# A change to a kernel

A Trainium2 kernel in raw Bass. Each change is traced through the code before it is run; then its result is given, and at the end why.

## The inputs

From the reference program:

~~~python
kernel_name = 'mk_prb_d1_jaxref_r8_3a9162'
~~~

The reference program's inputs, by name, type and shape:

~~~text
L0_attn_x: float32 [8, 512, 128]
L0_attn_norm_w: float32 [128]
L0_attn_in_proj_w: float32 [512, 128]
L0_attn_conv_w: float32 [256, 1, 4]
L0_attn_conv_b: float32 [256]
L0_attn_x_proj_w: float32 [40, 256]
L0_attn_dt_proj_w: float32 [256, 8]
L0_attn_dt_proj_b: float32 [256]
L0_attn_A_log: float32 [256, 16]
L0_attn_D_param: float32 [256]
L0_attn_out_proj_w: float32 [128, 256]
L0_ffn_w_router: float32 [8, 128]
L0_ffn_w_gate: float32 [8, 128, 352]
L0_ffn_w_up: float32 [8, 128, 352]
L0_ffn_w_down: float32 [8, 352, 128]
~~~

## The kernel

This version passes the check below. Parts that the changes do not touch are left out, as marked.

~~~python
import numpy as np
import concourse.bass as bass
from concourse import mybir
from contextlib import ExitStack
FP32 = mybir.dt.float32
FP16 = mybir.dt.float16
ALU = mybir.AluOpType
ACT = mybir.ActivationFunctionType
AX = mybir.AxisListType
def build(nc, x, norm_w, w_in, conv_w, conv_b, x_proj, dt_proj, dt_b, a_log, d_par, w_out,
          w_router, w_gu, w_dn, ident, rank8, before, tri, lanes, lanes16, xn_rows, y_slots, b_rows, out):
    P = 128
    NB, T, H = 8, 512, 128
    HW = H + 2
    TT = T // P
    NT = NB * TT
    NH = 2
    C = NH * P
    S = 16
    K = conv_w.shape[0]
    R = dt_proj.shape[0]
    E, F = w_gu.shape[0], w_gu.shape[2] // 2
    NF = 3
    FS = F // NF
    FW = F - (NF - 1) * FS
    FN = [FS] * (NF - 1) + [FW]
    NJ = 72
    assert NJ * P >= 2 * NT * P + E * (P - 1)
    CH = 4
    NXS = 5
    NW = 4
# ... lines 32 to 34 left out
    RMS_EPS = float(np.finfo(np.float32).eps)
# ... lines 36 to 40 left out
    with ctx:
# ... lines 42 to 46 left out
        rank_sb = sb("rank_sb", [P, E])
# ... lines 48 to 59 left out
        wr_sb = sb("wr_sb", [P, E])
# ... lines 61 to 64 left out
        both = [sb(f"both{i}", [P, 2, NT]) for i in range(4)]
# ... lines 66 to 70 left out
        lanes_sb = sb("lanes_sb", [1, NJ])
        lanes16_sb = sb("lanes16_sb", [P, (P + NJ) * NG8 + NT], FP16)
        before_sb = sb("before_sb", [P, P])
        tri_sb = sb("tri_sb", [P, 2, NT * E + E])
        one_sb = sb("one_sb", [P, 1])
        totc = sb("totc", [P, 2])
        stat = sb("stat", [P, NT, 6])
        which = sb("which", [P, NJ])
# ... lines 79 to 84 left out
        sel = sb("sel", [P, NT, E])
        tiles = sb("tiles", [P, E])
        ends = [sb(f"ends{i}", [P, 2 * E]) for i in range(2)]
        base = sb("base", [P, E])
# ... lines 89 to 94 left out
        hi_val = [sb(f"hi_val{i}", [P, NJ, NG8], FP16) for i in range(NSLOT)]
        src = sb("src", [P, NJ], mybir.dt.int32)
        slot = sb("slot", [P, 2, NT], mybir.dt.int32)
        tsum = sb("tsum", [1, NJ])
        texp = sb("texp", [1, NJ], mybir.dt.int32)
# ... lines 100 to 134 left out
        part_of = lambda i: wgu_sb[i // 2][:, (i % 2) * NT * E:(i % 2 + 1) * NT * E].rearrange("p (n e) -> p n e", e=E)
        lg, key, oh1, oh2 = [part_of(i) for i in range(4)]
        rank = wgu_sb[2][:, 0:NT * E].rearrange("p (n e) -> p n e", e=E)
        count = wgu_sb[2][:, NT * E:NT * E + E]
        tkey = wgu_sb[0][0:1, 0:NJ * E].rearrange("p (j e) -> p j e", e=E)
        red4 = wgu_sb[1][:, 512:512 + NT * 4].rearrange("p (n e) -> p n e", e=4)
        red2 = wgu_sb[1][:, 640:640 + NT * 2].rearrange("p (n e) -> p n e", e=2)
        tred4 = wgu_sb[1][0:1, 0:NJ * 4].rearrange("p (j e) -> p j e", e=4)
        tred2 = wgu_sb[1][0:1, 288:288 + NJ * 2].rearrange("p (j e) -> p j e", e=2)
        lane128 = lanes16_sb[:, 0:P * NG8].rearrange("p (l n) -> p l n", n=NG8)
        lane72 = lanes16_sb[:, P * NG8:(P + NJ) * NG8].rearrange("p (l n) -> p l n", n=NG8)
        val = lanes16_sb[:, (P + NJ) * NG8:(P + NJ) * NG8 + NT]
# ... lines 147 to 151 left out
        second, wts = st_flat[:, 0:NJ], st_flat[:, NJ:2 * NJ]
        assert NH * C == T and K == TT
        bank = [ctx.enter_context(nc.psum_tensor(f"bank{i}", [P, 512], FP32)) for i in range(8)]
        DBU = bank[0:2]
        XD = bank[5]
        HT = [bank[2 + q][:, :].rearrange("p (a c) -> p a c", a=2) for q in range(2)]
        YB = bank[2:4]
        FB = bank[4:6]
        GB, UB = bank[6], bank[7]
        DAB2, DAB3 = (bank[0], bank[1]), (bank[0], bank[1], bank[5])
        XHB, LGB, MAP = bank[6], bank[7], bank[6]
        z_bank = lambda b: FB[0] if b else UB
        names = """in_taps in_first in_late in_rest sp_relu sp_one c_own0 c_own1 c_own2 c_own3 in_x0 in_x1 in_x2 in_x3 w_in0 w_in1 w_in2 w_in3 w_scaled ones rk_mm xs_in0 xs_in1
                   xs_in2 xs_in3 xs_in4 wt_set which_rdy wt_rdy xn_o0 xn_o1 xt_mm xt_rdy th_rdy ga_rdy hid_rdy dn_mm ys_rdy ys_out0 ys_out1 first0
                   first1 first2 first3 first4 first5 first6 first7 both0 both1 both2 both3 both4 both5 both6 both7 part_mm comb dbuT_a sp_corr a_ready stats_bn st rms_rt xn_w xh_w
                   xh_pe xhT_c lgmm oh_out rt top_rdy sel_rdy tot_mm tot_out rk_out slot_rdy texp_rdy lohi_rdy lo_rdy hi_set hi_rdy map_mm src_rdy
                   exp_rt x_pad acc_w g_mm u_mm bct_rdy dbu_p row_mm dbu_0 b_st b_in0 b_in1 c_in0 c_in1
                   br_mm dbu_rdy da_rdy h_rdy p_rdy acc_mm y_out dd_rdy xc_mm x_th x_half u_rdy v_mm
# ... lines 170 to 176 left out
        assert len(SLOTS) == NJ
# ... lines 178 to 239 left out
        def _(sp):
# ... lines 241 to 244 left out
            for dst, src_of in ((dtw_sb, dt_proj), (wr_sb[:, :], w_router), (xp_sb[:, :, :], x_proj),
                                (a_sb[:, :, :], a_log), (rank_sb[:, :], rank8), (before_sb[:, :], before), (tri_sb[:, :, :], tri),
                                (lanes_sb[:, :], lanes), (lanes16_sb[:, :], lanes16), (d_sb[:, :], d_par), (wo_sb[:, :, :], w_out)):
                sp.dma_start(dst, src_of).then_inc(s["in_rest"], 16)
            def rows_kept(i):
                sp.wait_ge(s["xn_w"], (i + 1) * NT // 2)
# ... lines 251 to 257 left out
            def weights(j):
                wait(sp, "dn_mm", j - NW + 1)
                i = j % NW
                e = sp.value_load(texp[0:1, bass.ds(j, 1)], min_val=0, max_val=E - 1)
# ... lines 262 to 268 left out
            def rows_in(b, c):
# ... lines 270 to 273 left out
                sp.dma_start(b_ring[c % 2], b_rows[bass.ds(b * 2 * S + c * CH, CH), :].rearrange("(a s) t -> a (s t)", a=1).to_broadcast([P, CH * T])).then_inc(s[f"b_in{c % 2}"], 16)
            def spread_rows(dst, row, n):
                src_of = b_rows[bass.ds(row, n), :].rearrange("(a s) t -> a (s t)", a=1).to_broadcast([P, n * T])
# ... lines 277 to 285 left out
            def step(b, k):
# ... lines 287 to 302 left out
                if j is not None:
                    store(j)
                    if j + NW < NJ:
# ... lines 306 to 322 left out
            sp.wait_ge(s["texp_rdy"], 1)
# ... lines 324 to 344 left out
        def correct(eng, ops, b, hf):
            eng.wait_ge(s["sp_corr"], b)
            eng.wait_ge(s["sp_sum"], 2 * b + hf + 1)
            ops.tensor_tensor(sp_m[:, hf, :], sp_m[:, hf, :], sp_e[:, hf, :], ALU.subtract).then_inc(s["sp_rem"], 1)
# ... lines 349 to 353 left out
        def softplus(eng, ops, b, q, halves=(0, 1)):
            eng.wait_ge(s["sp_ln"], b + 2)
            wait(eng, "da_rdy", 2 * S * (b - 1))
            if b == 1:
                eng.wait_ge(s["p_rdy"], 8)
            for hf in halves:
                eng.wait_ge(s["sp_rem"], 2 * b + hf + 1)
                ops.tensor_tensor(delta[q][:, hf, :], sp_d[:, hf, :], sp_m[:, hf, :], ALU.add).then_inc(s["delta_rdy"], 1)
        def input_scale(eng, ops, b, q, halves=(0, 1)):
            if b == 2:
                eng.wait_ge(s["dut_mm"], 2)
            for hf in halves:
                eng.wait_ge(s["delta_rdy"], 2 * b + hf + 1)
                ops.tensor_tensor(du[q][:, hf, :], delta[q][:, hf, :], u_sb[b % 3][:, hf, :], ALU.mult).then_inc(s["du_rdy"], 1)
        @block.scalar
        def _(act):
            for dst, src_of in ((win_sb[:, :], w_in), (nw_sb[:, :], norm_w), (id_sb[:, :], ident)):
                act.dma_start(dst, src_of).then_inc(s["in_first"], 16)
            for dst, src_of in ((cb_sb[:, :], conv_b), (dtb_sb[:, :], dt_b)):
                act.dma_start(dst, src_of).then_inc(s["in_late"], 16)
            def root(n, sl):
                act.wait_ge(s["st"], n)
                nc.scalar.activation(both[1][:, :, sl], both[0][:, :, sl], ACT.Sqrt).then_inc(s["rms_rt"], 1)
            def xh_out(b):
                act.wait_ge(s["xh_pe"], b + 1)
# ... lines 379 to 385 stand in the diff
            def spread_choices():
                act.wait_ge(s["top_rdy"], 1)
                nc.scalar.activation(p2[:, :], kk[:, :], ACT.Exp).then_inc(s["exp_rt"], 1)
            root(ST_ROOT, slice(0, TT))
            xh_out(0)
            def decay(n):
                b, k = n // S, n % S
                i = IN_SBUF.index(n)
                for hf in range(NH):
                    if i >= ND:
                        act.wait_ge(s["h_rdy"], 2 * IN_SBUF[i - ND] + hf + 1)
                    if k == 0:
                        act.wait_ge(s["delta_rdy"], 2 * b + hf + 1)
                    nc.scalar.activation(da_of(n)[:, hf, :], delta[b % 2][:, hf, :], ACT.Exp,
                                         scale=a_sb[:, hf, k:k + 1]).then_inc(s["da_rdy"], 1)
            def decay_bank(n, hf):
                b, k = n // S, n % S
                m = 2 * k + hf
                wait(act, "p_rdy", freed(b, m))
# ... lines 405 to 410 left out
            def scaled(n):
# ... lines 412 to 416 left out
                    act.wait_ge(s["dbu_rdy"], 2 * turned_before(n - 1))
                else:
                    act.wait_ge(s["h_rdy"], 2 * (n - 1))
                    if b:
                        act.wait_ge(s["dut_rdy"], 2 * (b - 4))
                for t in range(TT):
                    last = nc.scalar.activation(dbuT[k % 2][:, t, :], duT[:, t, :], ACT.Copy,
                                                scale=bc_sb[q][:, t, k:k + 1])
                last.then_inc(s["dbuT_a"], 1)
            def input_turned(i):
                if i == 1:
                    act.wait_ge(s["o_rdy"], 5)
                for c in range(2):
                    act.wait_ge(s["dut_mm"], 2 * i + c + 1)
                    at = bank[2 + c] if i == 0 else FB[1 - c]
                    nc.scalar.activation(duT[:, 2 * c:2 * c + 2, :], at[:, :].rearrange("p (a c) -> p a c", a=2),
                                         ACT.Copy).then_inc(s["dut_rdy"], 1)
            def step0(k):
                if k + 2 < S:
# ... lines 436 to 441 stand in the diff
                    decay_bank(S, 0)
                if k == 3:
                    half_tanh(1, 1)
                if b_turn(k) is not None:
                    xh_out(b_turn(k))
                if k == 6:
                    rows(1)
                if k in (7, 8):
                    magnitudes(1, k - 7)
                    vanishing(1, k - 7)
                if k == 8:
                    totals_out()
# ... lines 454 to 465 stand in the diff
                more = b < NB - 1
                if b < 6:
                    decay_bank(g, 1)
                elif b == 6:
                    if k == 0:
                        decay_bank(g, 1)
                        y_evac(b - 1)
                        input_turned(1)
                    if k + 1 < S and g + 1 not in BY_PE:
                        decay_bank(g + 1, 0)
                elif k == 0:
                    decay(g + 1)
                if k == 0 and b != 6:
                    y_evac(b - 1)
                if b == NB - 1 and k == TURNED + 2:
                    y_evac(b)
                if b == 7:
                    if k + 2 < S:
# ... lines 484 to 517 left out
            def early(b, k):
# ... lines 519 to 526 left out
                if k in (TANH0, 14) and b + 2 < NB:
                    half_tanh(b + 2, k // 14)
# ... lines 529 to 537 left out
            def z_gate(b, k):
# ... lines 539 to 542 left out
                if 0 < b < 6:
# ... lines 544 to 548 left out
                    nc.scalar.activation(du_t[:, hf, :], z_bank(b)[:, :], ACT.Copy)
# ... lines 550 to 553 left out
            def projected(b):
                act.wait_ge(s["o_mm"], b + 1)
                act.wait_ge(s["z_rdy"], 2 * b + 3)
                nc.scalar.activation(du_t[:, 1, :], FB[0][:, :], ACT.Copy).then_inc(s["o_ev"], 1)
            def y_evac(b):
                last = (b + 1) * S if b < NB - 1 else (NB - 1) * S + TURNED + 1
                for i in range(2):
                    wait(act, "acc_mm", 2 * last - 1 + i)
                    at = y_sb if b < NB - 1 else y_end
                    nc.scalar.activation(at[:, 2 * i:2 * i + 2, :], HT[i], ACT.Copy).then_inc(s["y_out"], 1)
            def slots_out(j):
                act.wait_ge(s["xt_mm"], j + 1)
                wait(act, "u_mm", j - 1)
                nc.scalar.activation(xT[j % 2][:, :], XD[:, 0:P], ACT.Copy).then_inc(s["xt_rdy"], 1)
# ... lines 568 to 576 left out
            def out_out(j):
# ... lines 578 to 580 left out
                nc.scalar.activation(ys[j % 2][:, :], XD[:, P:P + H], ACT.Copy, scale=wts[:, j:j + 1]).then_inc(s["ys_rdy"], 1)
            def silu(c, hf):
# ... lines 583 to 585 left out
                nc.scalar.activation(u_sb[c % 3][:, hf, :], FB[hf][:, :], ACT.Silu,
                                     bias=cb_sb[:, hf:hf + 1]).then_inc(s["u_rdy"], 1)
            def half_tanh(c, hf):
                act.wait_ge(s["xc_mm"], 2 * c + hf + 1)
                wait(act, "du_rdy", 2 * (c - 2))
                if c == 2:
                    act.wait_ge(s["p_rdy"], 16)
                at = u_sb[c % 3][:, hf, :]
                nc.scalar.activation(at, FB[0][:, :], ACT.Tanh, scale=0.5,
                                     bias=cbh_sb[:, hf:hf + 1]).then_inc(s["x_th"], 1)
                act.wait_ge(s["x_th"], 2 * (c - 1) + hf + 1)
                nc.scalar.activation(at, at, ACT.Identity, scale=0.5, bias=sign_sb[:, 2:3]).then_inc(s["x_half"], 1)
            def rows(c):
                act.wait_ge(s["br_mm"], c + 1)
                wait(act, "b_st", 16 * c)
                nc.scalar.activation(bct, FB[0][0:2 * S + R, :], ACT.Copy).then_inc(s["bct_rdy"], 1)
# ... lines 602 to 621 left out
            def columns(c):
                act.wait_ge(s["bc_mm"], 1 + max(c - 5, 0))
                nc.scalar.activation(bc_sb[c % 2][:, :, :], FB[c in (0, 6)][:, :].rearrange("p (t c) -> p t c", t=TT)[:, :, 0:2 * S],
                                     ACT.Copy).then_inc(s["bc_rdy"], 1)
# ... lines 626 to 639 left out
            nc.scalar.activation(cbh_sb[:, :], cb_sb[:, :], ACT.Copy, scale=0.5)
            act.wait_ge(s["a_ready"], 1)
            nc.scalar.activation(a_sb[:, :, :], a_sb[:, :, :], ACT.Copy, scale=-1.0).then_inc(s["a_ready"], 1)
# ... lines 643 to 648 left out
            half_tanh(1, 0)
# ... lines 650 to 659 left out
        def _(pool):
            with nc.allow_non_contiguous_dma(reason="taps over all partitions"):
                pool.dma_start(cw_sb[:, :, :].rearrange("p k c -> p (k c)"),
                               conv_w.rearrange("(a k) c -> a (k c)", a=1).to_broadcast([P, K * C])).then_inc(s["in_taps"], 16)
            nc.gpsimd.memset(xhT[:, :, 0:K - 1], 0.0).then_inc(s["x_pad"], 1)
            nc.gpsimd.memset(bct_full[:, :], 0.0).then_inc(s["x_pad"], 1)
            nc.gpsimd.memset(one_sb[:, :], 1.0).then_inc(s["ones"], 1)
            for i, v in enumerate((1.0, -1.0, 0.5)):
                nc.gpsimd.memset(sign_sb[:, i:i + 1], v).then_inc(s["ones"], 1)
            for i in range(2):
                nc.gpsimd.memset(ends[i][:, 0:E], 0.0).then_inc(s["ones"], 1)
            pool.wait_ge(s["in_first"], FIRST)
            pool.wait_ge(s["in_taps"], 16)
            nc.gpsimd.tensor_scalar(wk_sb[:, 0, :], win_sb[:, 0:C], nw_sb[:, 0:1], 1.0, ALU.mult, ALU.mult).then_inc(s["w_scaled"], 1)
            pool.wait_ge(s["w_scaled"], 1)
            for k in range(K - 1, -1, -1):
                nc.gpsimd.tensor_tensor(wk_sb[:, k, :], wk_sb[:, 0, :], cw_sb[:, k, :], ALU.mult).then_inc(s["w_scaled"], 1)
            nc.gpsimd.tensor_scalar(wz_sb[:, :], win_sb[:, C:2 * C], nw_sb[:, 0:1], 1.0, ALU.mult, ALU.mult).then_inc(s["w_scaled"], 1)
            def normal(n0, n1):
                for n in range(n0, n1):
                    nc.gpsimd.tensor_scalar(xn_all[:, n, 0:H], x_sb[:, n, :], mean[:, n:n + 1], rstd[:, n:n + 1],
                                            ALU.subtract, ALU.mult).then_inc(s["xn_w"], 1)
            pool.wait_ge(s["st"], ST_NORM)
            normal(0, TT)
            pool.wait_ge(s["st"], 2 * ST_NORM)
            normal(TT, NT)
            pool.wait_ge(s["in_rest"], REST)
# ... lines 687 to 695 stand in the diff
            def rt(ins):
                cnt[0] += 1
                ins.then_inc(s["rt"], 1)
                pool.wait_ge(s["rt"], cnt[0])
            def tree(dst, v, t4, t2, op):
                rt(nc.gpsimd.tensor_tensor(t4, v[:, :, 0:4], v[:, :, 4:8], op))
                rt(nc.gpsimd.tensor_tensor(t2, t4[:, :, 0:2], t4[:, :, 2:4], op))
                rt(nc.gpsimd.tensor_tensor(dst, t2[:, :, 0], t2[:, :, 1], op))
            pool.wait_ge(s["oh_out"], 1)
            nc.gpsimd.tensor_tensor(sel[:, :, :], oh1, oh2, ALU.add).then_inc(s["sel_rdy"], 1)
            rt(nc.gpsimd.tensor_tensor(kk[:, :], m2[:, :], m1[:, :], ALU.subtract))
            nc.gpsimd.tensor_tensor(kk[:, :], kk[:, :], irms[:, :], ALU.mult).then_inc(s["top_rdy"], 1)
            for hf in range(NH):
                raise_sum(pool, nc.gpsimd, 1, hf)
            pool.wait_ge(s["rk_out"], 1)
            pool.wait_ge(s["ones"], 6)
            e0, e1 = [v[:, E:] for v in ends]
            rt(nc.gpsimd.tensor_scalar(tiles[:, :], count, 63.5, 1.0 / P, ALU.add, ALU.mult))
            rt(nc.gpsimd.tensor_scalar(tiles[:, :], tiles[:, :], MAGIC, 0.0, ALU.add, ALU.add))
            rt(nc.gpsimd.tensor_scalar(tiles[:, :], tiles[:, :], -MAGIC, 0.0, ALU.add, ALU.add))
            rt(nc.gpsimd.tensor_copy(e0, tiles[:, :]))
            rt(nc.gpsimd.tensor_tensor(e1, e0, ends[0][:, E - 1:2 * E - 1], ALU.add))
            rt(nc.gpsimd.tensor_tensor(e0, e1, ends[1][:, E - 2:2 * E - 2], ALU.add))
            rt(nc.gpsimd.tensor_tensor(e1, e0, ends[0][:, E - 4:2 * E - 4], ALU.add))
            rt(nc.gpsimd.tensor_tensor(base[:, :], e1, tiles[:, :], ALU.subtract))
            rt(nc.gpsimd.tensor_scalar(base[:, :], base[:, :], float(P), 0.0, ALU.mult, ALU.add))
            rt(nc.gpsimd.tensor_tensor(rank, rank, base[:, :].unsqueeze(1).to_broadcast([P, NT, E]), ALU.add))
            for c, oh in enumerate((oh1, oh2)):
                rt(nc.gpsimd.tensor_tensor(key, oh, rank, ALU.mult))
                tree(slotf[:, c * NT:(c + 1) * NT], key, red4, red2, ALU.add)
            nc.gpsimd.tensor_copy(slot[:, :, :].rearrange("p c n -> p (c n)"), slotf[:, :]).then_inc(s["slot_rdy"], 1)
            rt(nc.gpsimd.tensor_scalar(hi[:, :], slotf[:, :], -63.5, 1.0 / P, ALU.add, ALU.mult))
            rt(nc.gpsimd.tensor_scalar(hi[:, :], hi[:, :], MAGIC, 0.0, ALU.add, ALU.add))
            rt(nc.gpsimd.tensor_scalar(hi[:, :], hi[:, :], -MAGIC, 0.0, ALU.add, ALU.add))
# ... lines 730 to 744 stand in the diff
                nc.gpsimd.indirect_dma_start(xs[i][:, :], None, xn_rows,
                                             bass.IndirectOffsetOnAxis(ap=src[:, j:j + 1], axis=0)).then_inc(s[f"xs_in{i}"], 16)
            def scaled(n):
                b, k = n // S, n % S
                if k == 0:
                    pool.wait_ge(s["du_rdy"], 2 * b + 2)
                c = k // CH
                if k % CH == 0 or n - 1 not in BY_POOL:
# ... lines 753 to 758 stand in the diff
                                        b_ring[c % 2][:, k % CH, :].unsqueeze(1).to_broadcast([P, NH, T]),
                                        ALU.mult).then_inc(s["dbu_p"], 1)
            def step(b, k):
                g = b * S + k
                if g + 1 in BY_POOL:
                    scaled(g + 1)
                j = tile(g)
                if j is not None and j + NXS - 1 < NJ:
                    load(j + NXS - 1)
                if b < NB - 1:
                    front(b + 1, (b + 1) % 2, k)
                if 0 < b < 6:
                    if k in (6, 9):
                        gate_z(b, k == 9)
                    if k == S - 2:
                        residual(b - 1)
            def gate_z(b, i):
                hf = 1 - i
                pool.wait_ge(s["z_one"], 2 * b - 1 + i)
                nc.gpsimd.tensor_tensor(zs_sb[:, hf, :], zs_sb[:, hf, :], du_t[:, hf, :], ALU.mult).then_inc(s["z_rdy"], 1)
# ... lines 779 to 782 left out
            def front(b, q, k):
# ... lines 784 to 787 left out
                if k in DELTA_AT[b - 1]:
                    softplus(pool, nc.gpsimd, b, q, (DELTA_AT[b - 1].index(k),))
# ... lines 790 to 821 left out
            for b in range(1, NB):
                for k in range(S):
# ... lines 824 to 826 left out
                    if b == 5 and k == S - 2:
                        wait(pool, "ys_out0", 16 * NJ // 2)
                        wait(pool, "ys_out1", 16 * NJ // 2)
# ... lines 830 to 833 left out
        def _(dve):
# ... lines 835 to 843 left out
            def norms(n0, n1, roots):
# ... lines 845 to 850 left out
                st(nc.vector.tensor_tensor(a, me, mo, ALU.subtract))
                st(nc.vector.tensor_tensor(var, stat[:, sl, 2], stat[:, sl, 5], ALU.add))
                st(nc.vector.scalar_tensor_tensor(a, a, 0.25, a, ALU.mult, ALU.mult))
                st(nc.vector.scalar_tensor_tensor(var, var, 1.0 / H, a, ALU.mult, ALU.add))
                st(nc.vector.tensor_scalar(both[0][:, 0, sl], var, LN_EPS, None, ALU.add))
                st(nc.vector.tensor_scalar(both[0][:, 1, sl], var, 1.0 + RMS_EPS, LN_EPS * RMS_EPS, ALU.mult, ALU.add))
                assert cnt[0] == begun + ST_ROOT
                st(nc.vector.tensor_tensor(mean[:, sl], me, mo, ALU.add))
                st(nc.vector.tensor_scalar(mean[:, sl], mean[:, sl], 0.5, None, ALU.mult))
                dve.wait_ge(s["rms_rt"], roots)
                st(nc.vector.reciprocal(inv, root))
                st(nc.vector.tensor_tensor(b, inv, inv, ALU.mult))
                st(nc.vector.tensor_tensor(b, b, under, ALU.mult))
                st(nc.vector.tensor_scalar(b, b, -0.5, 1.5, ALU.mult, ALU.add))
                st(nc.vector.tensor_tensor(inv, inv, b, ALU.mult))
                assert cnt[0] == begun + ST_NORM
            def rows_normed(n0, n1):
                for n in range(n0, n1):
                    nc.vector.tensor_scalar(xh_all[:, n, :], x_sb[:, n, :], mean[:, n:n + 1], sxh[:, n:n + 1],
                                            ALU.subtract, ALU.mult).then_inc(s["xh_w"], 1)
            def choices():
                bcast = lambda v: v[:, :].unsqueeze(2).to_broadcast([P, NT, E])
                ranks = rank_sb[:, :].unsqueeze(1).to_broadcast([P, NT, E])
                dve.wait_ge(s["in_rest"], REST)
                dve.wait_ge(s["lgmm"], NT)
                st(nc.vector.tensor_copy(lg, LGB[:, 0:NT * E].rearrange("p (n e) -> p n e", e=E)))
                for m, oh in ((m1, oh1), (m2, oh2)):
                    st(nc.vector.tensor_reduce(m[:, :], lg, AX.X, ALU.max))
                    st(nc.vector.tensor_tensor(key, lg, bcast(m), ALU.is_equal))
                    st(nc.vector.tensor_tensor(key, key, ranks, ALU.mult))
                    st(nc.vector.tensor_reduce(kk[:, :], key, AX.X, ALU.max))
                    last = nc.vector.tensor_tensor(oh, bcast(kk), ranks, ALU.is_equal)
                    if m is m1:
                        st(last)
                        st(nc.vector.scalar_tensor_tensor(lg, oh, -3.0e38, lg, ALU.mult, ALU.add))
                last.then_inc(s["oh_out"], 1)
            def weights():
# ... lines 888 to 890 left out
                st(nc.vector.tensor_tensor(p2[:, :], p2[:, :], p1[:, :], ALU.mult))
                st(nc.vector.tensor_tensor(p2[:, :], p2[:, :], p1[:, :], ALU.subtract))
                for i, p in enumerate((p1, p2)):
                    nc.vector.tensor_scalar(xn_all[:, :, H + i], p[:, :], 0.5, None, ALU.mult).then_inc(s["wt_set"], 1)
            def one_hots(g):
                n0, v0, i = g * NG8, g % (NT // NG8) * NG8, g % NSLOT
                spread = lambda v, n: v.unsqueeze(1).to_broadcast([P, n, NG8])
# ... lines 898 to 902 left out
                nc.vector.tensor_tensor(hi_val[i][:, :, :], lane72, spread(hi16[:, n0:n0 + NG8], NJ), ALU.is_equal).then_inc(s["hi_set"], 1)
                dve.wait_ge(s["hi_set"], g + 1)
                nc.vector.tensor_tensor(hi_val[i][:, :, :], hi_val[i][:, :, :], spread(val[:, v0:v0 + NG8], NJ), ALU.mult).then_inc(s["hi_rdy"], 1)
            def sources():
                dve.wait_ge(s["map_mm"], 2 * NT)
                st(nc.vector.tensor_copy(second, MAP[:, NJ:2 * NJ]))
                st(nc.vector.tensor_tensor(which[:, :], MAP[:, 0:NJ], second, ALU.add))
                st(nc.vector.tensor_scalar(wts, which[:, :], 0.0, None, ALU.is_gt))
                nc.vector.scalar_tensor_tensor(src[:, 0:NJ], which[:, :], 2048.0, wts, ALU.add, ALU.subtract).then_inc(s["src_rdy"], 1)
# ... lines 912 to 920 left out
            def scan(b, k, hf):
# ... lines 922 to 937 left out
                nc.vector.tensor_tensor_scan(at, da_of(n)[:, hf, :] if n in IN_SBUF else at, inp, 0.0,
                                             ALU.mult, ALU.add).then_inc(s["h_rdy"], 1)
            def product(b, k, hf):
# ... lines 941 to 952 left out
                nc.vector.tensor_tensor(h_sb[k % 2][:, hf, :], bank_of(b, 2 * k + hf)[:, :], row, ALU.mult).then_inc(s["p_rdy"], 1)
            def gate(b):
# ... lines 955 to 957 left out
                for hf in range(NH):
                    nc.vector.tensor_tensor(g_sb[:, hf, :], zs_sb[:, hf, :], YB[hf][:, :], ALU.mult).then_inc(s["g_rdy"], 1)
            def unit(c, hf):
                dve.wait_ge(s["x_half"], 2 * (c - 1) + hf + 1)
                at = u_sb[c % 3][:, hf, :]
                nc.vector.scalar_tensor_tensor(at, FB[0][:, :], cb_sb[:, hf:hf + 1], at,
                                               ALU.add, ALU.mult).then_inc(s["u_rdy"], 1)
# ... lines 965 to 969 left out
            def first_product(j):
                dve.wait_ge(s["th_rdy"], j + 1)
                wait(dve, "hid_rdy", j)
                nc.vector.scalar_tensor_tensor(ga[:, :], th[:, :], 1.0, GB[0:FW, 0:NF * P], ALU.add, ALU.mult).then_inc(s["ga_rdy"], 1)
            def second_product(j):
# ... lines 975 to 977 left out
                nc.vector.tensor_tensor(hid[j % 2][:, :], ga[:, :], UB[0:FW, 0:NF * P], ALU.mult).then_inc(s["hid_rdy"], 1)
            def combine(b):
                dve.wait_ge(s["part_mm"], b + 2)
                dve.wait_ge(s["o_rdy"], b + 1)
                a_b = acc[:, b * TT:(b + 1) * TT, :]
                nc.vector.tensor_tensor(a_b, (GB, UB)[(b + 1) % 2][:, :].rearrange("p (t c) -> p t c", t=TT), a_b,
                                        ALU.add).then_inc(s["comb"], 1)
            def step0(k):
                scan(0, k, 0)
                scan(0, k, 1)
                product(0, k, 0)
                product(0, k, 1)
                if k == 0:
                    unit(1, 0)
                if k in LATE_ROWS:
                    rows_normed(*LATE_ROWS[k])
                if k == 5:
                    st(nc.vector.reciprocal(irms[:, :], sxh))
                    st(nc.vector.tensor_tensor(irms[:, :], irms[:, :], rstd, ALU.mult))
                if k == 4:
# ... lines 998 to 1011 stand in the diff
                if b >= 6:
                    scan(b, k, 1)
                if j is not None:
                    first_product(j)
                product(b, k, 0)
                if b < 6:
                    scan(b, k, 1)
                if j is not None:
                    second_product(j)
                product(b, k, 1)
                if k == 0:
                    gate(b - 1)
                if b == 1 and k == 0:
                    sources()
                if b > 5 and k == PROJECT_AT[b] + 1:
                    store(b - 1, GB)
                if b == 7 and k in z_step(b):
                    z_gate(b, k)
                elif b == 6 and k - 1 in z_step(b):
                    z_gate(b, k - 1)
                if k in (UNIT0, 14) and b + 2 < NB:
                    unit(b + 2, k // 14)
                if b * S + k in COMBINE_AT:
                    combine(COMBINE_AT[b * S + k])
            def z_gate(b, k):
# ... lines 1037 to 1039 left out
                nc.vector.scalar_tensor_tensor(zs_sb[:, hf, :], zs_sb[:, hf, :], 1.0, z_bank(b)[:, :], ALU.add,
                                               ALU.mult).then_inc(s["z_rdy"], 1)
# ... lines 1042 to 1047 left out
            def lost(hf):
                dve.wait_ge(s["sp_one"], hf + 1)
                nc.vector.scalar_tensor_tensor(sp_y[:, hf, :], sp_d[:, hf, :], -1.0, sp_y[:, hf, :],
                                               ALU.add, ALU.subtract).then_inc(s["sp_sum"], 1)
            def regained(hf):
                dve.wait_ge(s["sp_sum"], hf + 1)
                dve.wait_ge(s["sp_relu"], hf + 1)
                nc.vector.tensor_tensor(sp_m[:, hf, :], sp_m[:, hf, :], sp_y[:, hf, :], ALU.subtract).then_inc(s["sp_rem"], 1)
# ... lines 1056 to 1059 left out
            def first_input(hf):
                dve.wait_ge(s["du_rdy"], hf + 1)
                nc.vector.tensor_tensor(dbu[0][:, hf, :], du[0][:, hf, :], bank[0][:, :], ALU.mult).then_inc(s["dbu_0"], 1)
# ... lines 1063 to 1084 left out
            for hf in range(NH):
                wait(dve, "acc_mm", 2 * S * (b + 1) - 1 + hf)
                dve.wait_ge(s["z_rdy"], 2 * b + 2)
                nc.vector.tensor_tensor(g_sb[:, hf, :], zs_sb[:, hf, :], YB[hf][:, :], ALU.mult).then_inc(s["g_rdy"], 1)
# ... lines 1089 to 1093 left out
        @block.tensor
        def _(pe):
            MM = nc.tensor.matmul
            wk_flat = wk_sb[:, :, :].rearrange("p k c -> p (k c)")
            def keep(at, start=True):
                MM(at, id_sb[:, :], wk_flat[:, 0:at.shape[1]], start=start, stop=True, skip_group_check=True)
            def xh_turn(b):
                if b > 0:
                    pe.wait_ge(s["xhT_c"], b)
                for t in range(TT):
                    pe.wait_ge(s["xh_w"], b * TT + t + 1)
                    last = nc.tensor.transpose(XHB[:, t * P:(t + 1) * P], xh_all[:, b * TT + t, :], id_sb[:, :])
                last.then_inc(s["xh_pe"], 1)
            def logits(b):
                pe.wait_ge(s["xhT_c"], b + 1)
                for t in range(TT):
                    MM(LGB[:, (b * TT + t) * E:(b * TT + t + 1) * E], xhT[:, b, K - 1 + t * P:K - 1 + (t + 1) * P], wr_sb[:, :],
                       start=True, stop=True).then_inc(s["lgmm"], 1)
            def totals():
# ... lines 1113 to 1124 stand in the diff
                    last = MM(LGB[:, NT * E:NT * E + E], col(i), tri_sb[:, i, NT * E:], start=(i == 0), stop=(i == 1))
                last.then_inc(s["rk_mm"], 1)
            def inverse(g):
                pe.wait_ge(s["lo_rdy"], g + 1)
                pe.wait_ge(s["hi_rdy"], g + 1)
                at = g // (NT // NG8) * NJ
                for i in range(NG8):
                    MM(MAP[:, at:at + NJ], lo_oh[g % NSLOT][:, :, i], hi_val[g % NSLOT][:, :, i], start=(g == 0 and i == 0),
                       stop=(g == 7 and i == NG8 - 1)).then_inc(s["map_mm"], 1)
            sel_v = sel[:, :, :].rearrange("p n e -> p (n e)")
            def dbu_turn(b, k, halves=(0, 1)):
                n = b * S + k
                pe.wait_ge(s["dbuT_a"], turned_before(n) + 1)
                for hf in halves:
                    wait(pe, "p_rdy", freed(b, 2 * k + hf))
                    at = bank_of(b, 2 * k + hf)
                    for t in range(TT):
                        last = nc.tensor.transpose(at[:, t * P:(t + 1) * P], dbuT[k % 2][:, t, hf * P:(hf + 1) * P], id_sb[:, :])
                    last.then_inc(s["dbu_rdy"], 1)
            def input_turn(b, q):
# ... lines 1145 to 1147 left out
                if b == 6:
                    pe.wait_ge(s["u_rdy"], 2 * NB)
# ... lines 1150 to 1153 left out
                for i in range(2):
                    for t in (2 * i, 2 * i + 1):
                        for hf in range(NH):
                            at = FB[1 - i] if b else bank[2 + i]
                            last = nc.tensor.transpose(at[:, (t % 2) * C + hf * P:(t % 2) * C + (hf + 1) * P],
                                                       du[q][:, hf, t * P:(t + 1) * P], id_sb[:, :])
                    last.then_inc(s["dut_mm"], 1)
            def accumulate(n):
                b, k = n // S, n % S
                if b == NB - 1 and k > TURNED:
                    for hf in range(NH):
                        wait(pe, "p_rdy", 2 * n + hf + 1)
                        MM(YB[hf][:, :], id_sb[:, :], h_sb[k % 2][:, hf, :], start=False, stop=(k == S - 1),
# ... lines 1167 to 1171 left out
                for i in range(2):
                    for t in (2 * i, 2 * i + 1):
                        for hf in range(NH):
                            last = MM(HT[i][:, t % 2, hf * P:(hf + 1) * P], h_sb[k % 2][:, hf, t * P:(t + 1) * P], id_sb[:, :],
                                      is_transpose=True, start=(k == 0 and t % 2 == 0 and hf == 0), stop=(k == S - 1),
                                      skip_group_check=True)
                    last.then_inc(s["acc_mm"], 1)
            def skip(b, banks=(0, 1)):
                if b == 0:
                    pe.wait_ge(s["dd_rdy"], NH)
                for i in banks:
                    for t in (2 * i, 2 * i + 1):
                        for hf in range(NH):
                            last = MM(HT[i][:, t % 2, hf * P:(hf + 1) * P], u_sb[b % 3][:, hf, t * P:(t + 1) * P], dd_sb[:, hf, :],
                                      start=False, stop=False, skip_group_check=True)
            def conv(c, hf, taps):
                at = FB[hf if c == 0 else 0]
                if 0 in taps:
                    if c in (1, 2) and hf:
                        pe.wait_ge(s["u_rdy"], 2 * c + 1)
# ... lines 1192 to 1201 left out
                for tap in taps:
                    if c == 0 and hf == 0:
                        pe.wait_ge(s["w_scaled"], 1 + K - tap)
                    last = MM(at[:, :], wk_sb[:, tap, hf * P:(hf + 1) * P], xhT[:, c, tap:tap + T],
                              start=(tap == taps[0] if c == 0 else tap == 0), stop=(tap == taps[-1] if c == 0 else tap == K - 1))
                    if tap == (0 if c == 0 else K - 1):
                        last.then_inc(s["xc_mm"], 1)
            def rows(c):
                pe.wait_ge(s["u_rdy"], 2 * c + 2)
# ... lines 1211 to 1216 left out
                for hf in range(NH):
                    last = MM(FB[0][0:2 * S + R, :], xp_sb[:, hf, :], u_sb[c % 3][:, hf, :], start=(hf == 0), stop=(hf == 1))
                last.then_inc(s["br_mm"], 1)
            def steps_mm(c, hf):
# ... lines 1221 to 1223 left out
                MM(FB[0 if c else hf][:, :], dtw_sb[:, hf * P:(hf + 1) * P], bct_full[2 * S:2 * S + R, :],
                   start=True, stop=True).then_inc(s["v_mm"], 1)
            def columns(c):
# ... lines 1227 to 1230 left out
                elif c == 6:
                    pe.wait_ge(s["ys_rdy"], NJ)
                elif c:
                    pe.wait_ge(s["z_rdy"], 2 * c)
                for t in range(TT):
                    last = nc.tensor.transpose(FB[c in (0, 6)][:, t * P:(t + 1) * P], bct_full[:, t * P:(t + 1) * P], id_sb[:, :])
                last.then_inc(s["bc_mm"], 1)
            def z_mm(b, k):
# ... lines 1239 to 1250 left out
                MM(z_bank(b)[:, :], wz_sb[:, hf * P:(hf + 1) * P], xhT[:, b, K - 1:], start=True,
                   stop=True).then_inc(s["z_mm"], 1)
            def y_turn(b):
                pe.wait_ge(s["y_out"], 2 * b + 2)
                at = y_sb if b < NB - 1 else y_end
                for hf in range(NH):
                    for t in range(TT):
                        last = MM(YB[hf][:, t * P:(t + 1) * P], at[:, t, hf * P:(hf + 1) * P], id_sb[:, :], is_transpose=True,
                                  start=(t == 0), stop=(b < NB - 1), skip_group_check=True)
                    last.then_inc(s["yb_mm"], 1)
            def part(b, c):
                if c == 0:
                    if b in (5, 1):
                        pe.wait_ge(s["ga_rdy"], NJ)
                        wait(pe, "o_rdy", 6 if b == 1 else 0)
                    elif b in (0, 2):
                        pe.wait_ge(s["hid_rdy"], NJ)
# ... lines 1268 to 1272 left out
                last = MM((GB, UB)[i % 2][:, :], id_sb[:, :], yg[i % 4][:, c, :], start=(c == 0), stop=(c == 1 and b < 5),
                          skip_group_check=True)
                if c:
                    last.then_inc(s["part_mm"], 1)
            def last_parts(c):
# ... lines 1278 to 1282 left out
                for h in range(2):
                    MM((GB, UB)[h][:, 0:2 * H], id_sb[:, :], yg[i % 4][:, c, 2 * h * H:2 * (h + 1) * H], start=(c == 0), stop=False,
                       skip_group_check=True)
            def project(b, at, half=None):
                pe.wait_ge(s["g_rdy"], 2 * b + 2)
                for t in range(TT) if half is None else (2 * half, 2 * half + 1):
                    for hf in range(NH):
                        last = MM(at[:, t * H:(t + 1) * H], g_sb[:, hf, t * P:(t + 1) * P], wo_sb[:, hf, :],
                                  start=(hf == 0 and half is None), stop=(hf == 1), skip_group_check=True)
                if half != 0:
                    last.then_inc(s["o_mm"], 1)
# ... lines 1294 to 1300 left out
            def down(j):
                wait(pe, "hid_rdy", j + 1)
                wait(pe, "ys_rdy", j)
                wait(pe, "xt_rdy", min(j + 3, NJ))
                for c in range(NF):
                    last = MM(XD[:, P:P + H], hid[j % 2][0:FN[c], c * P:(c + 1) * P], wd_sb[j % NW][0:FN[c], c, :], start=(c == 0), stop=(c == NF - 1))
                last.then_inc(s["dn_mm"], 1)
            def gate(j):
                pe.wait_ge(s["xt_rdy"], j + 1)
                pe.wait_ge(s[f"w_in{j % NW}"], 32 * (j // NW + 1))
                wait(pe, "ga_rdy", j)
                for c in range(NF):
                    last = MM(GB[0:FW, c * P:(c + 1) * P], wgu_sb[j % NW][:, c * FS:c * FS + FW], xT[j % 2][:, :], start=True, stop=True)
                last.then_inc(s["g_mm"], 1)
            def up(j):
                wait(pe, "hid_rdy", j)
                for c in range(NF):
                    last = MM(UB[0:FW, c * P:(c + 1) * P], wgu_sb[j % NW][:, F + c * FS:F + c * FS + FW], xT[j % 2][:, :], start=True, stop=True)
                last.then_inc(s["u_mm"], 1)
            def step0(k):
                if k == 1:
                    dbu_turn(0, 2, (0,))
                    accumulate(0)
                    dbu_turn(0, 2, (1,))
# ... lines 1325 to 1330 stand in the diff
                        dbu_turn(0, k + 1, (0, 1) if k == 0 else (0,))
                for g in MAP_STEP.get(k, ()):
                    inverse(g)
                if k in (2, 3):
                    conv(1, 1, (2 * k - 4, 2 * k - 3))
                if k == 5:
                    rows(1)
                if k in SKIPPED0:
# ... lines 1339 to 1346 stand in the diff
                    conv(2, 1, (2 * k - 26, 2 * k - 25))
                if k + 1 in z_step(0):
                    z_mm(0, k)
                if b_turn(k) is not None:
                    xh_turn(b_turn(k))
                for i in LOGITS_AT.get(k, ()):
                    logits(i)
                if k == 7:
                    steps_mm(1, 0)
                    steps_mm(1, 1)
                if k in (0, 4):
                    keep(LGB[:, 2 * C - 2 * H + 2 * E:])
                if k >= 12:
                    keep(MAP[:, 2 * NJ:], k == 12)
                    keep(MAP[:, 2 * NJ:], False)
            def step(b, k):
                g = b * S + k
                prev, here, nxt, nn = tile(g - 1), tile(g), tile(g + 1), tile(g + 2)
                if k == 0:
# ... lines 1366 to 1408 left out
                if b == 5 and k >= 12 or b == 6 and k < 7:
                    pe.wait_ge(s["ga_rdy"], NJ)
                    keep(GB[:, 0:256 if g + 1 in BY_PE else 512])
                elif b == 7 and k in (1, 3, 5, 12):
                    pe.wait_ge(s["hid_rdy"], NJ)
# ... lines 1414 to 1418 left out
                elif k == PROJECT_AT[b]:
                    pe.wait_ge(s["w_scaled"], 7)
                    pe.wait_ge(s["u_rdy"], 2 * (b + 2) + 1)
# ... lines 1422 to 1429 left out
            for i in range(3):
                MM(LGB[:, :], id_sb[:, :], win_sb[:, :], start=True, stop=True)
# ... lines 1432 to 1440 left out
            MM(bank[0][:, :], id_sb[0:2 * S, 0:1].to_broadcast([2 * S, P]), bct_full[0:2 * S, :],
# ... lines 1442 to 1450 left out
            keep(LGB[:, 2 * C - 2 * H + 2 * E:])
# ... lines 1452 to 1457 left out
            for hf in range(NH):
                pe.wait_ge(s["g_rdy"], 2 * (NB - 1) + hf + 1)
                for i in range(2):
                    for t in (2 * i, 2 * i + 1):
                        last = MM((GB, UB)[i][:, (t % 2) * H:(t % 2 + 1) * H], g_sb[:, hf, t * P:(t + 1) * P], wo_sb[:, hf, :],
                                  start=False, stop=(hf == NH - 1), skip_group_check=True)
                    if hf == NH - 1:
                        last.then_inc(s["o_mm"], 1)
# ... lines 1466 to 1520 left out
~~~

## The check

Each version is built for the chip and then run in the instruction-level simulator with its race detector on. The run must end, and the outputs must be finite and agree with the reference within bounds. A version can fail by a data race, a semaphore race, a deadlock, NaN or inf, wrong values, a read of memory that it has not written, or a refusal by the build. The simulator fills memory that was never written with NaN and refuses most reads of bytes that still belong to an earlier tile.

## Change 1, to the kernel above

~~~diff
--- before.py
+++ after.py
@@ -379,7 +379,7 @@
                 nc.scalar.activation(xhT[:, b, K - 1:], XHB[:, :], ACT.Copy).then_inc(s["xhT_c"], 1)
             def totals_out():
                 act.wait_ge(s["tot_mm"], 1)
-                nc.scalar.activation(totc[:, :], LGB[:, 0:2], ACT.Copy).then_inc(s["tot_out"], 1)
+                nc.scalar.activation(totc[:, :], LGB[:, NT * E + E:NT * E + E + 2], ACT.Copy).then_inc(s["tot_out"], 1)
             def ranks_out():
                 act.wait_ge(s["rk_mm"], 1)
                 nc.scalar.activation(wgu_sb[2][:, 0:NT * E + E], LGB[:, 0:NT * E + E], ACT.Copy).then_inc(s["rk_out"], 1)
@@ -436,6 +436,10 @@
                     scaled(k + 2)
                 if k in z_step(0):
                     z_gate(0, k)
+                if k == 9:
+                    ranks_out()
+                if k == 15:
+                    half_tanh(2, 1)
                 if k + 2 < S:
                     decay(k + 2)
                 elif k + 1 == S:
@@ -454,12 +458,11 @@
                 if k == 9:
                     spread_choices()
                     rounded(1)
-                    ranks_out()
                 if k == 10:
                     corrected(1)
                     logarithm(1)
-                if k in (12, 15):
-                    half_tanh(2, k // 15)
+                if k == 12:
+                    half_tanh(2, 0)
             def step(b, k):
                 g = b * S + k
                 prev, here, nxt, nn = tile(g - 1), tile(g), tile(g + 1), tile(g + 2)
@@ -687,9 +690,9 @@
             nc.gpsimd.tensor_scalar(wo_sb[:, :, :], wo_sb[:, :, :], 0.5, 1.0, ALU.mult, ALU.mult).then_inc(s["w_scaled"], 1)
             for hf in range(NH):
                 nc.gpsimd.tensor_scalar(dd_sb[:, hf, :], id_sb[:, :], d_sb[:, hf:hf + 1], 1.0, ALU.mult, ALU.mult).then_inc(s["dd_rdy"], 1)
+            pool.wait_ge(s["xh_w"], NT)
+            pool.wait_ge(s["xn_w"], NT)
             for b in range(NB):
-                pool.wait_ge(s["xh_w"], b * TT + TT)
-                pool.wait_ge(s["xn_w"], b * TT + TT)
                 nc.gpsimd.tensor_tensor(acc[:, b * TT:(b + 1) * TT, :], x_sb[:, b * TT:(b + 1) * TT, :],
                                         xn_all[:, b * TT:(b + 1) * TT, 0:H], ALU.add).then_inc(s["acc_w"], 1)
             cnt = [0]
@@ -730,15 +733,18 @@
             rt(nc.gpsimd.tensor_scalar(lo[:, :], hi[:, :], -float(P), 0.0, ALU.mult, ALU.add))
             nc.gpsimd.tensor_tensor(lo16[:, :], lo[:, :], slotf[:, :], ALU.add).then_inc(s["lohi_rdy"], 1)
             nc.gpsimd.tensor_copy(hi16[:, :], hi[:, :]).then_inc(s["lohi_rdy"], 1)
+            rt(nc.gpsimd.tensor_tensor(tkey[:, :, :], lanes_sb[0:1, 0:NJ].unsqueeze(2).to_broadcast([1, NJ, E]),
+                                       ends[1][0:1, E:2 * E].unsqueeze(1).to_broadcast([1, NJ, E]), ALU.subtract))
+            rt(nc.gpsimd.tensor_scalar(tkey[:, :, :], tkey[:, :, :], 0.0, 1.0, ALU.is_ge, ALU.mult))
+            tree(tsum[:, :], tkey, tred4, tred2, ALU.add)
+            nc.gpsimd.tensor_scalar(texp[:, 0:NJ], tsum[:, :], float(E - 1), None, ALU.min).then_inc(s["texp_rdy"], 1)
+            pool.wait_ge(s["u_rdy"], 5)
             for hf in range(NH):
                 correct(pool, nc.gpsimd, 1, hf)
-            softplus(pool, nc.gpsimd, 1, 1)
+            softplus(pool, nc.gpsimd, 1, 1, (0,))
+            pool.wait_ge(s["hi_rdy"], 4)
+            softplus(pool, nc.gpsimd, 1, 1, (1,))
             input_scale(pool, nc.gpsimd, 1, 1)
-            for e in range(E):
-                rt(nc.gpsimd.tensor_scalar(tkey[:, :, e], lanes_sb[0:1, 0:NJ], ends[1][0:1, E + e:E + e + 1], 1.0,
-                                           ALU.is_ge, ALU.mult))
-            tree(tsum[:, :], tkey, tred4, tred2, ALU.add)
-            nc.gpsimd.tensor_scalar(texp[:, 0:NJ], tsum[:, :], float(E - 1), None, ALU.min).then_inc(s["texp_rdy"], 1)
             def load(j):
                 i = j % NXS
                 wait(pool, "wt_rdy", j - NXS + 1)
@@ -753,6 +759,7 @@
                     pool.wait_ge(s[f"b_in{c % 2}"], 16 * ((b - 1) * 2 + c // 2 + 1))
                 if n == S:
                     pool.wait_ge(s["dbu_rdy"], 2 * (S - 2))
+                    pool.wait_ge(s["hi_rdy"], 6)
                 else:
                     pool.wait_ge(s["h_rdy"], 2 * (n - 1))
                 nc.gpsimd.tensor_tensor(dbu[k % 2][:, :, :], du[b % 2][:, :, :],
@@ -998,14 +1005,16 @@
                     unit(1, 1)
                 if k == 7:
                     choices()
-                if k in (12, 15):
-                    unit(2, k // 15)
+                if k == 15:
+                    unit(2, 1)
                 if k in z_step(0):
                     z_gate(0, k)
                 if k == 10:
                     weights()
                 for g in HOT_STEP.get(k, ()):
                     one_hots(g)
+                if k == 12:
+                    unit(2, 0)
             def step(b, k):
                 j = tile(b * S + k)
                 scan(b, k, 0)
@@ -1113,12 +1122,12 @@
                 pe.wait_ge(s["sel_rdy"], 1)
                 pe.wait_ge(s["ones"], 1)
                 for i in range(2):
-                    last = MM(LGB[:, i:i + 1], sel_v[:, i * P:(i + 1) * P], one_sb[:, :], start=True, stop=True)
+                    last = MM(LGB[:, NT * E + E + i:NT * E + E + i + 1], sel_v[:, i * P:(i + 1) * P], one_sb[:, :], start=True, stop=True)
                 last.then_inc(s["tot_mm"], 1)
+                MM(LGB[:, 0:NT * E], before_sb[:, :], sel_v, start=True, stop=False)
             def ranking():
                 pe.wait_ge(s["tot_out"], 1)
                 col = lambda i: totc[:, i:i + 1].to_broadcast([P, P])
-                MM(LGB[:, 0:NT * E], before_sb[:, :], sel_v, start=True, stop=False)
                 for i in range(2):
                     MM(LGB[:, 0:NT * E], col(i), tri_sb[:, i, 0:NT * E], start=False, stop=(i == 1))
                 for i in range(2):
@@ -1325,6 +1334,8 @@
                 else:
                     if k > 2:
                         dbu_turn(0, k, (1,))
+                    if k == 9:
+                        ranking()
                     if k > 0:
                         accumulate(k - 1)
                     if k + 1 < S:
@@ -1339,8 +1350,6 @@
                     skip(0, (SKIPPED0.index(k),))
                 if k == 8:
                     totals()
-                if k == 9:
-                    ranking()
                 if k in (10, 11):
                     conv(2, 0, (2 * k - 20, 2 * k - 19))
                 if k in (13, 14):
~~~

### Trace

1. The hunks in order.
- `totals_out`: ACT reads `LGB[:, NT * E + E:NT * E + E + 2]` instead of columns 0:2, into `totc`. `LGB` is `bank[7]`.
- ACT `step0`: `ranks_out()` at k=9 and `half_tanh(2, 1)` at k=15 move ahead of `decay`/`decay_bank`; `half_tanh(2, 0)` stays at 12.
- Pool `acc`: the per-b waits become two full waits on `xh_w` and `xn_w`.
- Pool routing: `tkey`/`tsum`/`texp` move ahead of `correct`/`softplus` and are rebuilt as one subtract and one compare. New waits are `u_rdy` 5 and `hi_rdy` 4, and the softplus is split by half.
- Pool `scaled(16)`: adds a wait `hi_rdy` 6.
- DVE `step0`: `unit(2, 0)` moves to the end of k=12.
- PE `totals`: outputs move to columns NT*E+E+i, and the `before_sb` matmul moves from `ranking` to the end of `totals`.
- PE `step0`: `ranking()` moves ahead of `accumulate(8)` at k=9.

2. Column bounds. NT = 8*4 = 32, and `tree` takes columns 0:4 and 4:8, so E = 8. NT*E = 256 and NT*E+E = 264, so the totals occupy columns 264 and 265. `keep(LGB[:, 2 * C - 2 * H + 2 * E:])` begins at 512-256+16 = 272. The ranks use 0:256 and the counts 256:264. No column overlaps another, and 266 < 512.

3. Do the written bits survive the split rank group? The totals matmuls use `start=True`, and so does `MM(LGB[:, 0:NT * E], before_sb[:, :], sel_v, start=True, stop=False)`. The last of these sets the bits of 0:256. The next matmul meant for these columns is `start=False` in `ranking`. Between them, step 8 has no `keep` on `LGB` (only k 0 and 4), and the logits are over, because `choices` at k=7 waits `lgmm` NT and `sel_rdy` follows it. `z_mm(0, k)` writes bank 7 too, but the contents of `z_step(0)` and lines 1239 to 1250 are left out; an earlier `ranking` gives no new room for it. The count group at 256:264 clears bits only after the rank group has stopped. The sums are right.

4. Does the moved matmul overwrite unread logits? `totals` waits `sel_rdy` 1, which Pool raises after `oh_out`, after DVE's `lg` copy has completed under `st`. That closes it.

5. Is ACT's read of bank 7 ordered against the moved matmul? PE issues two totals matmuls, then `last.then_inc(s["tot_mm"], 1)` attaches to the second, and only then comes `MM(LGB[:, 0:NT * E], before_sb ...)` with no semaphore. ACT does `act.wait_ge(s["tot_mm"], 1)` and reads `LGB[:, 264:266]`. The increment fires when the second totals matmul completes. From that moment PE may write columns 0:256 of bank 7 on all 128 partitions while ACT reads columns 264:266 of bank 7 on all 128 partitions. `tot_mm` = 1 says nothing about the later matmul. PE does not wait for ACT until `pe.wait_ge(s["tot_out"], 1)` in `ranking`, which stands after it.

6. Do disjoint columns excuse this? The Trainium skill, "PSUM — Partial Sum Buffer", says that a collision is by bank and 32-partition quadrant: a TensorE write with a ScalarE read raises the error even at disjoint columns, and the hardware does not arbitrate. All four quadrants are shared here. Before the change, the `before_sb` matmul stood after the `tot_out` wait, so ACT's read had ended; that wait served the bank as well as the columns.

7. Could another wait order the pair? On PE, after the totals in step 8 there is nothing between them and the moved matmul. On ACT, `totals_out` is in step 8 and its only printed wait is `tot_mm`. If ACT is late, because of `scaled(10)`, `decay(10)` or `magnitudes`, the matmul may be over in time, yet nothing forces that. If ACT already stands at the wait, its read begins on that increment, while the matmul follows in PE's queue with no wait: a 256-column fp32 matmul against a short ACT copy. The pair is unordered. For contrast, `down(j)` writes `XD[:, P:P + H]` while `slots_out` reads `XD[:, 0:P]`, and it carries `wait(pe, "xt_rdy", min(j + 3, NJ))`, an order across disjoint columns of one bank.

8. Does the early `ranks_out` deadlock? ACT at k=9 waits `rk_mm`. PE needs `dbu_turn(0, 9, (1,))`, whose `dbuT` comes from `scaled(9)` at ACT step 7, and `tot_out` from ACT step 8. Both precede. `spread_choices` needs `top_rdy`, which Pool raises before waiting `rk_out`. No cycle.

9. Pool's new waits. `u_rdy` 5: `silu` gives 2, `unit(1, *)` gives 2, and `unit(2, 0)` at DVE k=12 gives the fifth. It needs `half_tanh(2, 0)` at ACT k=12 and DVE's `one_hots`, whose `lohi_rdy` is raised before Pool's wait. `hi_rdy` 4 and 6 come from `one_hots` in `step0`; `HOT_STEP` is left out. ACT's `decay_bank(S, 0)` at k=15 needs `delta_rdy` 3, given by the half-0 softplus before the `hi_rdy` 4 wait. Nothing printed closes a cycle.

10. The rebuilt `tkey`. `lanes - ends`, then `is_ge` 0, equals the old `lanes >= end`; the operands are SBUF on Pool, partition 0, shape [1, 72, 8]. `ends[1][0:1, E:2 * E]` is e1, whose last writing instruction was waited on by `rt`. `tkey` covers columns 0:576 of `wgu_sb[0]`, and `tred4` covers 0:288 of `wgu_sb[1]`, over `lg`, `key` and `oh1`, whose last readers are the earlier `tree` calls, waited on by `rt`. `texp_rdy` now frees SP's weight loads earlier; the printed readers of the three scratch slots all precede it on Pool.

11. Remaining moves. The `acc` waits ask for NT = 32 counts, which the last b asked for anyway. `half_tanh(2, 1)` at k=15 follows the conv taps of k 13 and 14. `unit(2, 1)` follows at DVE 15. These close on `xc_mm` and `x_half`.

12. Weighing. The arithmetic, the accumulation bits and the waits hold on the printed lines. The one open place is step 5: the `before_sb` write into bank 7 and ACT's totals read of bank 7 are unordered in all four quadrants. The forecast is a PSUM bank conflict reported as a data race. The residual chance of passing lies in ACT coming late and the conflict being judged by time, or in judging by bytes alone.

Verdict before the run: it fails with a data race (chance of passing: 33 in 100).

### Result

The version failed with a data race.

~~~text
PsumBankConflict: PSUM bank conflict (core 0): Activation READ(bank7) and the earlier PE WRITE(bank7) both use PSUM bank 7, partitions 0-31, and nothing orders them: the earlier instruction is PE instruction #250 and engine Activation is only synchronized with PE instructions through #249.
Prior Instruction I-7482 :  PE Matmult out=[dt.float32@bank7_set:[[512, 128], [1, 256]]] in=[dt.float32@sel_set:[[256, 128], [1, 256]], dt.float32@before_sb_set:[[128, 128], [1, 128]]] start_tensor_calc=True stop_tensor_calc=False tile_size=(128, 128) tile_position=(0, 0) 
Current Instruction I-1987 : ACT Activation wait:S[tot_mm]>=1 out=[dt.float32@totc_set:[[2, 128], [1, 2]]] in=[dt.float32@bank7_set+264:[[512, 128], [1, 2]], 0, 1, 0] func=ActivationFunctionType.Copy  update:S[tot_out]++1
~~~

## Trying a fix

Step 5 found this fault. PE #250, I-7482, is the `before_sb` matmul into columns 0:256 of bank 7; I-1987 is `totals_out` reading columns 264:266. `tot_mm` covers PE only through #249, so the increment belongs on the moved matmul.

~~~diff
--- before.py
+++ after.py
@@ -1123,7 +1123,6 @@
                 pe.wait_ge(s["ones"], 1)
                 for i in range(2):
-                    last = MM(LGB[:, NT * E + E + i:NT * E + E + i + 1], sel_v[:, i * P:(i + 1) * P], one_sb[:, :], start=True, stop=True)
-                last.then_inc(s["tot_mm"], 1)
-                MM(LGB[:, 0:NT * E], before_sb[:, :], sel_v, start=True, stop=False)
+                    MM(LGB[:, NT * E + E + i:NT * E + E + i + 1], sel_v[:, i * P:(i + 1) * P], one_sb[:, :], start=True, stop=True)
+                MM(LGB[:, 0:NT * E], before_sb[:, :], sel_v, start=True, stop=False).then_inc(s["tot_mm"], 1)
             def ranking():
                 pe.wait_ge(s["tot_out"], 1)
~~~

Matmuls complete in program order, so `tot_mm` 1 now means that both totals and the `before_sb` product have landed. The next rank matmul still waits `tot_out`. Order and start flags stay, so the written bits and sums stay; the count of increments stays one. ACT now reads closed columns while the group at 0:256 is open, which a group check might refuse. A hidden race in the moved Pool, ACT or DVE work is the larger risk. Chance of passing: 77 in 100.

The patched version passed the check.

The run confirms that `tot_mm` on the `before_sb` matmul orders the pair, and that the check accepts ACT's read while the rank group is open; the patched version was not run on a chip. The patch cures the fault. It gives up the overlap of that matmul with `totals_out`, not its hoist ahead of the `tot_out` wait. Behind that wait in `ranking` is another place. The other hunks passed together; no run tested one alone.

## Why change 1 failed

The deciding rule is in the Trainium skill's PSUM page: two engines must be ordered per bank and 32-partition quadrant, not per address. In the kernel before the change the `before_sb` matmul stood behind `pe.wait_ge(s["tot_out"], 1)`, so ACT's read had to complete first.

The fault can matter on a chip: the page measured that a TensorE write overlapping a ScalarE read raises `PSUM_COLLISION`, disjoint columns included, and that a colliding read can return wrong data. Whether these two would overlap in time on a chip was not tested.

The trace in hindsight. The forecast before the first run was right. Step 5 decided it, with step 6 for the rule and step 7 for the missing wait.

Step 10 is false in "whose last readers are the earlier `tree` calls". That holds for `key`; the last printed reader of `oh1` is `rt(nc.gpsimd.tensor_tensor(key, oh, rank, ALU.mult))`, and `lg` is last read by DVE in `choices`. Its list also omits `oh2`, at columns 256:512, which `tred4` at 0:288 enters. Its closing "all precede it on Pool" is false too: the readers of `lg`, `key` and `oh1` in `choices` run on DVE, and precede `texp_rdy` through `oh_out`.

The failing run settles step 12's doubt about bytes: for this PSUM pair of two engines the checker names a missing order and a shared bank and partitions, although the columns are disjoint.

Steps 3 and 9 lean on left-out lines: `z_step(0)`, `HOT_STEP`, `silu`'s calls and part of `decay_bank`. Step 3's "gives no new room for it" overlooks the hoist: in PE `step0`, `z_mm(0, k)` stands after `totals()`, so the split rank group is already open there in step 8, and only left-out lines, those of `z_step(0)` or of `z_mm`, can rule that write out. The patched version keeps that split and passed, so the sums held and no wait deadlocked.

To carry over. When a matmul is hoisted ahead of a wait on another engine's PSUM read, check whether that read touches the same bank and quadrants, even at other columns. A semaphore raised by an earlier matmul says nothing about the one issued after it.
